# Stage 1 three-part q/k split shared between the Scalar and Vector engines, with reordered Vector work in the stage 1 prologue and loop

A Trainium2 kernel in raw Bass, reviewed for correctness before it was run.

## The reference

~~~python
import numpy as np
import jax
import jax.numpy as jnp
def _softmax(x, axis=-1):
    return jax.nn.softmax(x, axis=axis)
def _gelu(x):
    return jax.nn.gelu(x, approximate=True)
def _silu(x):
    return jax.nn.silu(x)
def _sigmoid(x):
    return jax.nn.sigmoid(x)
def _layernorm(x, axis=-1, eps=1e-05):
    m = jnp.mean(x, axis=axis, keepdims=True)
    v = jnp.var(x, axis=axis, keepdims=True)
    return (x - m) / jnp.sqrt(v + eps)
def _scatter_add(tgt, idx, src, axis=0):
    return tgt.at[idx].add(src)
def _segment_sum(src, seg, n):
    return jax.ops.segment_sum(src, seg, n)
kernel_name = 'mk_lm_tower_d1_tok_ids1024_r4_8da2a8'
def setup_inputs(seed: int=0):
    np.random.seed(seed)
    _w = jnp.asarray
    def _rec_inputs():
        import jax
        import jax.numpy as jnp
        _rk = jax.random.key(seed)
        x = jax.random.randint(jax.random.fold_in(_rk, 1), (16, 256), 0, 12564, jnp.int32)
        return x
    x = _rec_inputs()
    def _L0_tok_setup():
        import jax, jax.numpy as jnp
        import numpy as np
        NUM_EMB = 50257
        EMB_DIM = 256
        RANK = 8
        LORA_ALPHA = 8
        SCALING = LORA_ALPHA / RANK ** 0.5
        key = jax.random.key(seed)
        k1, k2, k3, k4 = jax.random.split(key, 4)
        x = jax.random.randint(k1, (8, 1024), 0, NUM_EMB, dtype=jnp.int64)
        weight = jax.random.normal(k2, (NUM_EMB, EMB_DIM), dtype=jnp.float32)
        bound = float(np.sqrt(3.0) * np.sqrt(2.0 / 6.0) / np.sqrt(RANK))
        lora_A = jax.random.uniform(k3, (NUM_EMB, RANK), dtype=jnp.float32, minval=-bound, maxval=bound)
        lora_B = jax.random.normal(k4, (RANK, EMB_DIM), dtype=jnp.float32) * 0.02
        return {'x': x, 'weight': weight, 'lora_A': lora_A, 'lora_B': lora_B}
    _L0_tok_all = _L0_tok_setup()
    _L0_tok_in = {k: v for k, v in _L0_tok_all.items() if k in ('weight', 'lora_A', 'lora_B')}
    del _L0_tok_all
    def _L0_attn_setup():
        import math
        import jax, jax.numpy as jnp
        import numpy as np
        B, T, C, H = (8, 256, 256, 16)
        HD = C // H
        key = jax.random.key(seed)
        ks = jax.random.split(key, 7)
        return {'x': jax.random.normal(ks[0], (B, T, C), dtype=jnp.float32), 'Wattn': jax.random.normal(ks[1], (C, 3 * C), dtype=jnp.float32) * 0.02, 'battn': jax.random.normal(ks[2], (3 * C,), dtype=jnp.float32) * 0.02, 'Wproj': jax.random.normal(ks[3], (C, C), dtype=jnp.float32) * 0.02, 'bproj': jax.random.normal(ks[4], (C,), dtype=jnp.float32) * 0.02, 'embk': jax.random.normal(ks[5], (T, HD), dtype=jnp.float32) * 0.02, 'embv': jax.random.normal(ks[6], (T, HD), dtype=jnp.float32) * 0.02}
    _L0_attn_all = _L0_attn_setup()
    _L0_attn_in = {k: v for k, v in _L0_attn_all.items() if k in ('Wattn', 'battn', 'Wproj', 'bproj', 'embk', 'embv')}
    del _L0_attn_all
    def _L0_ffn_setup():
        import jax, jax.numpy as jnp
        import numpy as np
        DIM = 256
        DEPTH = 7
        PAR = 8
        N_NODES = 2 ** (DEPTH + 1) - 1
        WIDTH = PAR * N_NODES
        key = jax.random.key(seed)
        k1, k2, k3, k4 = jax.random.split(key, 4)
        init_k = float(np.sqrt(1.0 / DIM))
        init_k2 = float(np.sqrt(1.0 / ((DEPTH + 1) * PAR)))
        oldx = jax.random.normal(k1, (4, 512, DIM), dtype=jnp.float32)
        W_in = jax.random.uniform(k2, (WIDTH, DIM), jnp.float32, -init_k, init_k)
        b_in = jax.random.uniform(k3, (WIDTH,), jnp.float32, -init_k, init_k)
        W_out = jax.random.uniform(k4, (DIM, WIDTH), jnp.float32, -init_k2, init_k2)
        return {'oldx': oldx, 'W_in': W_in, 'b_in': b_in, 'W_out': W_out}
    _L0_ffn_all = _L0_ffn_setup()
    _L0_ffn_in = {k: v for k, v in _L0_ffn_all.items() if k in ('W_in', 'b_in', 'W_out')}
    del _L0_ffn_all
    return {'x': x, 'L0_tok_weight': _L0_tok_in['weight'], 'L0_tok_lora_A': _L0_tok_in['lora_A'], 'L0_tok_lora_B': _L0_tok_in['lora_B'], 'L0_attn_Wattn': _L0_attn_in['Wattn'], 'L0_attn_battn': _L0_attn_in['battn'], 'L0_attn_Wproj': _L0_attn_in['Wproj'], 'L0_attn_bproj': _L0_attn_in['bproj'], 'L0_attn_embk': _L0_attn_in['embk'], 'L0_attn_embv': _L0_attn_in['embv'], 'L0_ffn_W_in': _L0_ffn_in['W_in'], 'L0_ffn_b_in': _L0_ffn_in['b_in'], 'L0_ffn_W_out': _L0_ffn_in['W_out']}
def reference(x, L0_tok_weight, L0_tok_lora_A, L0_tok_lora_B, L0_attn_Wattn, L0_attn_battn, L0_attn_Wproj, L0_attn_bproj, L0_attn_embk, L0_attn_embv, L0_ffn_W_in, L0_ffn_b_in, L0_ffn_W_out):
    import jax
    import jax.numpy as jnp
    def _L0_tok_ref(x, weight, lora_A, lora_B):
        import jax, jax.numpy as jnp
        import numpy as np
        NUM_EMB = 50257
        EMB_DIM = 256
        RANK = 8
        LORA_ALPHA = 8
        SCALING = LORA_ALPHA / RANK ** 0.5
        base_out = weight[x]
        lora_out = jnp.einsum('bsr,rd->bsd', lora_A[x], lora_B)
        return base_out + lora_out * SCALING
    def _L0_attn_ref(x, Wattn, battn, Wproj, bproj, embk, embv):
        import math
        import jax, jax.numpy as jnp
        import numpy as np
        B, T, C, H = (8, 256, 256, 16)
        HD = C // H
        b, t, c = x.shape
        qkv = x @ Wattn + battn
        q, k, v = jnp.split(qkv, 3, axis=-1)
        q = q.reshape(b, t, H, HD).transpose(0, 2, 1, 3)
        k = k.reshape(b, t, H, HD).transpose(0, 2, 1, 3)
        v = v.reshape(b, t, H, HD).transpose(0, 2, 1, 3)
        idx = jnp.arange(t)
        rel = jnp.tril(idx[:, None] - idx[None, :])
        rk = embk[rel]
        rv = embv[rel]
        scale = 1.0 / math.sqrt(HD)
        att1 = jnp.einsum('bhtd,bhsd->bhts', q, k) * scale
        att2 = jnp.einsum('bhtd,tsd->bhts', q, rk)
        att = att1 + att2
        causal = idx[None, :] <= idx[:, None]
        att = jnp.where(causal[None, None], att, -jnp.inf)
        att = jax.nn.softmax(att, axis=-1)
        y1 = jnp.einsum('bhts,bhsd->bhtd', att, v)
        y2 = jnp.einsum('bhts,tsd->bhtd', att, rv)
        y = (y1 + y2).transpose(0, 2, 1, 3).reshape(b, t, c)
        return y @ Wproj + bproj
    def _L0_ffn_ref(oldx, W_in, b_in, W_out):
        import jax, jax.numpy as jnp
        import numpy as np
        DIM = 256
        DEPTH = 7
        PAR = 8
        N_NODES = 2 ** (DEPTH + 1) - 1
        WIDTH = PAR * N_NODES
        x = oldx.reshape(-1, DIM)
        B = x.shape[0]
        logits = x @ W_in.T + b_in
        decisions = (logits > 0).astype(jnp.int32).reshape(B, PAR, N_NODES)
        acts = jax.nn.silu(logits).reshape(B, PAR, N_NODES)
        current = jnp.zeros((B, PAR), dtype=jnp.int32)
        dmap = jax.nn.one_hot(current, N_NODES, dtype=acts.dtype)
        for d in range(DEPTH):
            cur_platform = 2 ** d - 1
            next_platform = 2 ** (d + 1) - 1
            moves = jnp.take_along_axis(decisions, current[..., None], axis=2)[..., 0]
            current = (current - cur_platform) * 2 + moves + next_platform
            dmap = dmap + jax.nn.one_hot(current, N_NODES, dtype=acts.dtype)
        masked = acts * jax.lax.stop_gradient(dmap)
        out = masked.reshape(B, WIDTH) @ W_out.T
        return out.reshape(oldx.shape)
    h = _L0_tok_ref(x, L0_tok_weight, L0_tok_lora_A, L0_tok_lora_B)
    h = h + _L0_attn_ref(_layernorm(h, axis=-1), L0_attn_Wattn, L0_attn_battn, L0_attn_Wproj, L0_attn_bproj, L0_attn_embk, L0_attn_embv)
    h = h + _L0_ffn_ref(_layernorm(h, axis=-1), L0_ffn_W_in, L0_ffn_b_in, L0_ffn_W_out)
    return h
_drawn_inputs = setup_inputs
def setup_inputs(seed=0):
    import zlib
    import numpy as np
    out = dict(_drawn_inputs(seed))
    spreads = {}
    factors = {'L0_attn_embk': 36.657, 'L0_attn_embv': 8.0, 'L0_attn_battn': 2.667}
    for name, (base, spread) in spreads.items():
        noise = np.random.default_rng([zlib.crc32(name.encode()), seed]).standard_normal(out[name].shape)
        drawn = base * np.exp(spread * noise) if base else spread * noise
        out[name] = jnp.asarray(drawn.astype(out[name].dtype))
    for name, factor in factors.items():
        out[name] = (out[name] * factor).astype(out[name].dtype)
    return out
~~~

## The kernel before

This version passed the check below.

Parts that the change does not touch are left out, as marked.

~~~python
import math
import numpy as np
import concourse.bass as bass
from concourse import mybir
from contextlib import ExitStack
F32 = mybir.dt.float32
BF16 = mybir.dt.bfloat16
F32R = mybir.dt.float32r
U32 = mybir.dt.uint32
ALU = mybir.AluOpType
ACT = mybir.ActivationFunctionType
AX = mybir.AxisListType
P = 128
BATCH, T, C, H = 16, 256, 256, 16
HD = C // H
TOK = BATCH * T
G = 8
GT = TOK // G
TILES = GT // P
GB = GT // T
BH = GB * H
CM = C // P
RANK = 8
LORA_SCALE = 8 / math.sqrt(RANK)
QK_SCALE = 1 / math.sqrt(HD)
EPS = 1e-5
PAR, DEPTH = 8, 7
WT = 2 * PAR
Q_PARTS = (0, 0, 1, 1, 0, 2)
K_PARTS = (0, 1, 0, 1, 2, 0)
KS = len(Q_PARTS) * HD
MASK = -1e30
SPAN = T + P
BLOCK = 8
JC = 16
QT = T // 4
# ... lines 37 to 63 left out
def tower_kernel(nc, idx, tok_w, lora_a, lora_b, wattn, battn, vbias, wproj, bproj, embk_rev, embv_pad,
                 w_in, b_in, w_out, ident_in, tree_in, thr_in, out):
    ctx = ExitStack()
    with ctx:
        def sb(name, shape, dt=F32):
            return ctx.enter_context(nc.sbuf_tensor(name, shape, dt))
        def sem(name):
            return ctx.enter_context(nc.semaphore(name))
        def two(name):
            return [sem(f"{name}{n}") for n in range(2)]
        h_d = nc.dram_tensor("h_d", (TOK, C), F32, kind="Internal").ap()
        h2_d = nc.dram_tensor("h2_d", (TOK, C), F32, kind="Internal").ap()
        v_d = nc.dram_tensor("v_d", (TOK, C), F32, kind="Internal").ap()
        qk_d = nc.dram_tensor("qk_d", (2, 3, C, TOK), BF16, kind="Internal").ap()
        y1_d = nc.dram_tensor("y1_d", (C, TOK), F32, kind="Internal").ap()
        y2_d = nc.dram_tensor("y2_d", (C, TOK), F32, kind="Internal").ap()
        ps = ctx.enter_context(nc.psum_tensor("ps", [P, 8, 512], F32))
        def rows(dram, g):
            return dram[bass.ds(g * GT, GT), :].rearrange("(i p) c -> p i c", p=P)
        ident = sb("ident", [P, P])
        small = sb("small", [P, 32])
        consts = sem("consts")
        kb_ready = sem("kb_ready")
        psum_clear = sem("psum_clear")
        CONSTS = 16 * 5
# ... lines 89 to 93 left out
        def sb1(name, shape, dt=F32):
            return stage1.enter_context(nc.sbuf_tensor(name, shape, dt))
# ... lines 96 to 98 left out
        var_ready, std_ready, xn_ready, x_transposed, xt_ready = (sem(n) for n in ("var_ready", "std_ready", "xn_ready", "x_transposed", "xt_ready"))
        qk_full, qk_copied, qk_rest, qk_part2, qk_part3 = (sem(n) for n in ("qk_full", "qk_copied", "qk_rest", "qk_part2", "qk_part3"))
        v_full, v_copied, wa_rounded, wa_split, xt_rounded = (sem(n) for n in ("v_full", "v_copied", "wa_rounded", "wa_split", "xt_rounded"))
        h_stored, v_stored, parts_stored = two("h_stored"), two("v_stored"), [sem(f"parts_stored{n}") for n in range(4)]
        dve_chain, ek_chain = sem("dve_chain"), sem("ek_chain")
        wa = sb1("wa", [P, CM, 3 * C])
# ... lines 105 to 116 left out
        xt_lo = [sb1(f"xt_lo{n}", [P, CM, GT], F32R) for n in range(2)]
        x32 = [sb1(f"x32_{n}", [P, GT]) for n in range(4)]
        rest = [sb1(f"rest{n}", [P, GT]) for n in range(2)]
        parts = [sb1(f"parts{n}", [P, 3, GT], BF16) for n in range(4)]
        v_out = [sb1(f"v_out{n}", [P, TILES, C]) for n in range(2)]
        stage1_stored = [(h_stored, 16 * G // 2), (v_stored, 16 * G // 2), (parts_stored, 16 * G)]
        LN_LINKS = 7
        def layer_norm(dve, call, src, st, mvt, lnt, dst, variance, std, done, chain, between=lambda: None):
            n = [call * LN_LINKS]
            def link(ins):
# ... lines 127 to 136 left out
            nc.vector.tensor_scalar(lnt[:, 0, :], mvt[:, :, 1], EPS, None, ALU.add).then_inc(variance, 1)
            between()
            dve.wait_ge(std, call + 1)
            link(nc.vector.reciprocal(lnt[:, 2, :], lnt[:, 1, :]))
# ... lines 141 to 144 left out
            for i in range(TILES):
                ins = nc.vector.tensor_scalar(dst[:, i, :], src[:, i, :], mvt[:, i, 0:1], lnt[:, 2, i:i + 1],
                                              ALU.subtract, ALU.mult)
            link_last = ins
            link_last.then_inc(done, 1)
        stage1.close()
        stage2 = ExitStack()
        def sb2(name, shape, dt=F32):
            return stage2.enter_context(nc.sbuf_tensor(name, shape, dt))
# ... lines 154 to 185 left out
        A_USES = SPAN // JC
        ROUND_AT = 21
# ... lines 188 to 190 left out
        A_ORDER = [n for c in range(4) for n in range(c, A_USES, 4)]
        A_AT = {6 + k: k for k in range(A_USES)}
        BACK_AT, YT_AT, PROJ_AT = (22, 23), (25, 26), (28, 30)
        COPIES = [0 if x < 4 or x >= BH - 3 else 1 for x in range(BH)]
# ... lines 195 to 199 left out
        def a_bank(g, k):
            return k % 2 if first(g) else 1
        def y2_bank(g, c):
            return 1 if last(g) and c % 2 == 1 else 7
        def tail_bank(g):
            return 0 if last(g) else 7
        def lagged(g, par, s, lag):
            if s >= lag:
                return [] if beyond(g) else [(g, par, s - lag)]
            return [] if first(g) else [(g - 1, 1 - par, s - lag + BH)]
        stage2.close()
        stage3 = ExitStack()
        def sb3(name, shape, dt=F32):
            return stage3.enter_context(nc.sbuf_tensor(name, shape, dt))
        wo_hi = sb3("wo_hi", [P, WT, C], F32R)
        raw = ExitStack()
        wi = raw.enter_context(nc.sbuf_tensor("wi", [P, CM, WT * P], F32))
        wo = raw.enter_context(nc.sbuf_tensor("wo", [P, WT, C], F32))
# ... lines 218 to 248 left out
        TAIL_BACK_AT, TAIL_YT_AT, TAIL_PROJ_AT = (2, 3), (4, 5), (6, 7)
        block = ctx.enter_context(nc.Block())
        def start_q(eng, g, par):
            for n, p in enumerate(Q_PARTS):
                src = qk_d[0, p, :, bass.ds(g * GT, GT)].rearrange("(h d) t -> d h t", d=HD)
                dst = q_stack[par][n * HD:(n + 1) * HD, :, :]
                eng.dma_start(dst.rearrange("d (h b) t -> d h (b t)", h=H), src).then_inc(q_loaded[par], 16)
        def start_v(eng, g, par):
            eng.dma_start(v_in[par][:], rows(v_d, g)).then_inc(v_loaded[par], 16)
        def start_k(eng, g, part):
            for n, p in enumerate(K_PARTS):
                src = qk_d[1, p, part * C // 2:(part + 1) * C // 2, bass.ds(g * GT, GT)].rearrange("(h d) t -> d h t", d=HD)
                dst = k_stack[n * HD:(n + 1) * HD, part * BH // 2:(part + 1) * BH // 2, :]
                eng.dma_start(dst.rearrange("d (h b) t -> d h (b t)", h=H // 2), src).then_inc(k_loaded[part], 16)
        @block.sync
        def _(sp):
            sp.dma_start(idx_sb[:], idx).then_inc(idx_loaded, 16)
            sp.dma_start(ident[:], ident_in).then_inc(consts, 16)
            sp.dma_start(small[:, 0:6], battn).then_inc(consts, 16)
            sp.dma_start(small[:, 8:8 + WT], b_in).then_inc(consts, 16)
            sp.dma_start(small[:, 24:26], thr_in).then_inc(consts, 16)
            sp.dma_start(lb[:], lora_b).then_inc(consts, 16)
            sp.dma_start(wa[:], wattn.rearrange("(m p) n -> p m n", p=P)).then_inc(w_loaded, 16)
# ... lines 272 to 276 left out
            def store_qkv(g, half, par):
                for u in range(4):
                    sp.wait_ge(qk_part3, 4 * g + u + 1)
                    apart(sp, sp_waited)
                    dst = qk_d[u // 2, :, (u % 2) * P:(u % 2 + 1) * P, bass.ds(g * GT, GT)]
                    sp.dma_start(dst.rearrange("n p t -> p n t"), parts[u][:]).then_inc(parts_stored[u], 16)
                sp.wait_ge(v_copied, 2 * (g + 1))
                apart(sp, sp_waited)
                sp.dma_start(rows(v_d, g), v_out[par][:]).then_inc(v_stored[par], 16)
            def body1(g, half, par):
                if not beyond(g + 2):
                    store_h(g + 2, half + 1, par)
                if last(g):
                    for s in parts_stored:
                        sp.wait_ge(s, 16)
                    sp.wait_ge(v_stored[0], 16)
# ... lines 293 to 320 left out
            def store_y(g):
                sp.wait_ge(y1_copied, 4 * (g + 1))
                apart(sp, sp_waited)
                for q in range(4):
                    dst = y1_d.rearrange("(a q d) t -> q d a t", q=4, d=HD)[q][:, :, bass.ds(g * GT, GT)]
                    sp.dma_start(dst, y1s[32 * q:32 * q + HD, :, :]).then_inc(y1_stored, 16)
                sp.wait_ge(y2_copied, 4 * (g + 1))
                apart(sp, sp_waited)
                for q in range(4):
                    for b in range(GB):
                        dst = y2_d.rearrange("(h d) t -> d h t", d=HD)[:, :, bass.ds(g * GT + b * T + q * QT, QT)]
                        src = y2s[32 * q:32 * q + HD, :, :].rearrange("p (h b) t -> p b h t", b=GB)[:, b]
                        sp.dma_start(dst, src).then_inc(y2_stored, 16)
                sp.wait_ge(y1_stored, 64 * (g + 1))
                apart(sp, sp_waited)
# ... lines 336 to 367 left out
            def last2(g, half, par):
# ... lines 369 to 376 left out
                store_y(g)
            groups(sp, lambda: None, body2, last2)
            def store(g, half, par):
                sp.wait_ge(out_ready, g + 1)
                apart(sp, sp_waited)
                sp.dma_start(rows(out, g), o3[par][:]).then_inc(out_stored[par], 16)
            def body3(g, half, par):
                if first(g):
# ... lines 385 to 387 left out
                    sp.wait_ge(h2_stored, 16 * G)
                else:
                    load_h(g + 1, 1 - par)
                store(g, half, par)
            groups(sp, lambda: None, body3, store)
            for s in out_stored:
                sp.wait_ge(s, 16 * G // 2)
# ... lines 395 to 400 left out
                nc.gpsimd.tensor_copy(idx_g[par][:], idx_sb[:, bass.ds(g * TILES, TILES)]).then_inc(idx_ready, 1)
                pool.wait_ge(idx_ready, g + 1)
                apart(pool, pool_waited)
                for i in range(TILES):
                    off = bass.IndirectOffsetOnAxis(ap=idx_g[par][:, i:i + 1].bitcast(U32), axis=0)
                    pool.indirect_dma_start(staged[par][:, i, :], None, tok_w, off).then_inc(gathered[par], 16)
                    pool.indirect_dma_start(staged_a[par][:, i, :], None, lora_a, off).then_inc(gathered[par], 16)
            gather(0, 0, 0)
            gather(1, 0, 1)
            with pool.Fori(0, 3) as i:
                gather(i * 2 + 2, i + 1, 0)
                gather(i * 2 + 3, i + 1, 1)
            pool.wait_ge(gathered[1], 32 * TILES * G // 2)
            for n in range(2):
                nc.gpsimd.memset(q_stack[n][KS:KS + 1, :, :], 1.0).then_inc(ones_ready, 1)
            nc.gpsimd.memset(r_stack[0:KS, T:SPAN], 0.0).then_inc(ones_ready, 1)
            nc.gpsimd.memset(r_stack[KS:KS + 1, 0:T], 0.0).then_inc(ones_ready, 1)
            nc.gpsimd.memset(r_stack[KS:KS + 1, T:SPAN], MASK).then_inc(ones_ready, 1)
            pool.wait_ge(ek_split, 1)
            for n, part in enumerate(K_PARTS):
                pool.dma_start(r_stack[n * HD:(n + 1) * HD, 0:T], ekp[:, part, :]).then_inc(ek_stacked, 16)
            def tail(g):
                pool.wait_ge(yc_loaded, 32 * (g + 1))
                nc.gpsimd.tensor_tensor(y1c[:], y1c[:], y2c[:], ALU.add).then_inc(y_summed, 1)
                pool.wait_ge(h_loaded, 16 * (g + 1))
                for a in range(2):
                    pool.wait_ge(proj_ready, 2 * g + a + 1)
                    rows_a = slice(2 * a, 2 * a + 2)
                    nc.gpsimd.tensor_tensor(hin[:, rows_a], hin[:, rows_a], yn[:, rows_a], ALU.add).then_inc(h2_ready, 1)
            tail(0)
            with pool.Fori(0, 3) as i:
                tail(i * 2 + 1)
                tail(i * 2 + 2)
            tail(G - 1)
        @block.scalar
        def _(act):
            def copy_at(g):
                act.wait_ge(a_transposed, g + 1)
                nc.scalar.activation(at[:], ps[0:RANK, 0, :], ACT.Copy).then_inc(at_copied, 1)
            def root1(g):
                act.wait_ge(var_ready, g + 1)
                nc.scalar.activation(ln[:, 1, :], ln[:, 0, :], ACT.Sqrt).then_inc(std_ready, 1)
            def round_xt(g, par):
                act.wait_ge(x_transposed, g + 1)
                nc.scalar.activation(xt_hi[par][:], ps[:, 3:5, :], ACT.Copy).then_inc(xt_rounded, 1)
            def back1(g, u0, u1):
                for u in range(u0, u1):
                    act.wait_ge(qk_full, 4 * g + u + 1)
                    need(act, qk_part3, 4 * g + u - 3)
                    need(act, parts_stored[u], 16 * g)
                    bias = small[:, u:u + 1] if u < 2 else small[:, 4 + u:5 + u]
                    for dst in (x32[u][:], parts[u][:, 0, :]):
                        ins = nc.scalar.activation(dst, ps[:, 5 + u % 2, :], ACT.Identity, bias=bias,
                                                   scale=1.0 if u < 2 else QK_SCALE)
                    ins.then_inc(qk_copied, 1)
            def first1():
                copy_at(0)
                root1(0)
                copy_at(1)
                round_xt(0, 0)
                root1(1)
            def body1(g, half, par):
                if not beyond(g + 1):
                    round_xt(g + 1, 1 - par)
                if not beyond(g + 2):
                    copy_at(g + 2)
                back1(g, 0, 2)
                if not beyond(g + 2):
                    root1(g + 2)
                back1(g, 2, 4)
            act.wait_ge(consts, CONSTS)
            act.wait_ge(kb_ready, 1)
            act.wait_ge(w_loaded, 32)
            nc.scalar.activation(wa_hi[:], wa[:], ACT.Copy).then_inc(wa_rounded, 1)
            deep_groups(act, first1, body1)
            def copy_att2(g, half, par, k):
                n = A_ORDER[k]
                if k % (A_USES // 4) == 0:
                    need(act, y2_full, 4 * (g - 2) + n + 1)
                act.wait_ge(att2_full, A_USES * g + k + 1)
                nc.scalar.activation(att[par][:, :, n * JC:(n + 1) * JC],
                                     ps[:, a_bank(g, k), :].rearrange("p (j x) -> p x j", x=BH), ACT.Copy).then_inc(att2_copied, 1)
            def exps(g, half, par, x):
                act.wait_ge(max_ready, BH * g + x + 1)
                need(act, pt_full, BH * g + x - 1)
                sc, pr = ps[:, 2 + x % 2, :], probs[x % 2]
                h, b = x // GB, x % GB
                nc.scalar.activation(pr[:, 0:P], sc[:, 0:P], ACT.Exp, bias=neg_max[:, x, 0:1],
                                     accum_out=sums[par][:, h, b, 0:1])
                nc.scalar.activation(pr[:, P:SPAN], sc[:, P:SPAN], ACT.Exp, bias=neg_max[:, x, 1:2],
                                     accum_out=sums[par][:, h, b, 1:2]).then_inc(exp_done, 1)
            def copy_pt(g, half, par, x):
                act.wait_ge(pt_full, BH * g + x + 1)
                nc.scalar.activation(att[par][:, x, :], ps[:, 4 + x % 2, 0:SPAN], ACT.Copy).then_inc(pt_copied[0], 1)
            def copy_y1(g, nb):
                act.wait_ge(y1_full, 4 * g + nb + 1)
                need(act, y1_stored, 64 * g)
                nc.scalar.activation(y1s[:, nb, :], ps[:, 6, :], ACT.Copy).then_inc(y1_copied, 1)
            def tail_yt(g, m):
                act.wait_ge(yt_full, 2 * g + m + 1)
                nc.scalar.activation(yt[:, m, :], ps[:, tail_bank(g), :], ACT.Copy).then_inc(yt_copied, 1)
            def y1_done(g, s):
                if s >= 13 and (s - 13) % BLOCK == 0:
                    copy_y1(g, (s - 13) // BLOCK)
                if s == 5 and not first(g):
                    copy_y1(g - 1, 3)
            def pairs(g, par, s):
                for gg, pp, x in lagged(g, par, s, 2):
                    exps(gg, 0, pp, x)
                for gg, pp, x in lagged(g, par, s, 3):
                    if COPIES[x] == 0:
                        copy_pt(gg, 0, pp, x)
            def attention(g, half, par, following):
                for s in range(BH):
                    if not first(g) and s - 1 in YT_AT:
# ... lines 516 to 524 left out
            def first2():
                for s, count in ((qk_full, 4 * G), (v_copied, 2 * G), (xt_ready, G), (h_stored[0], 8 * G), (h_stored[1], 8 * G)):
                    act.wait_ge(s, count)
                for n in range(A_USES):
# ... lines 529 to 537 left out
            def round_w(p):
                cols = slice(2 * P * p, 2 * P * (p + 1))
                nc.scalar.activation(wi_hi[:, :, cols], wi[:, :, cols], ACT.Copy)
                nc.scalar.activation(wo_hi[:, 2 * p:2 * p + 2, :], wo[:, 2 * p:2 * p + 2, :], ACT.Copy).then_inc(w_hi, 1)
            groups(act, first2, lambda g, half, par: attention(g, half, par, True), last2)
            def root3(g):
                act.wait_ge(var3, g + 1)
                nc.scalar.activation(ln3[:, 1, :], ln3[:, 0, :], ACT.Sqrt).then_inc(std3, 1)
            def copy_x3(g, par):
                act.wait_ge(x3_transposed, g + 1)
                nc.scalar.activation(x_hi[par][:], ps[:, 0:2, :], ACT.Copy).then_inc(x_rounded, 1)
            def silus(g, p):
                for m in range(2):
                    if m == 0:
                        act.wait_ge(dec_ready, PAR * g + p + 1)
                    else:
                        act.wait_ge(logit_full, WT * g + 2 * p + 2)
                    need(act, masked_ready, WT * g + 2 * (p - 2) + m + 1)
                    nc.scalar.activation(acts[p % 2][m][:], ps[:, 2 + m, :], ACT.Silu,
                                         bias=small[:, 8 + 2 * p + m:9 + 2 * p + m]).then_inc(acts_ready, 1)
            def high(g, p):
                for m in range(2):
                    act.wait_ge(masked_ready, WT * g + 2 * p + m + 1)
                    need(act, ffn_full, PAR * g + p - 1)
                    nc.scalar.activation(m_hi[p % 2][m][:], masked[p % 2][m][:], ACT.Copy).then_inc(hi_ready, 1)
            def first3():
                root3(0)
                copy_x3(0, 0)
            def trees(g, half, par, following):
                for p in range(PAR + 1):
                    if first(g) and p in TAIL_YT_AT:
                        tail_yt(G - 1, TAIL_YT_AT.index(p))
                    if p < PAR:
                        silus(g, p)
                    if p >= 1:
                        high(g, p - 1)
                    if p == 3 and following:
                        root3(g + 1)
                    if p == 7 and following:
                        copy_x3(g + 1, 1 - par)
            groups(act, first3, lambda g, half, par: trees(g, half, par, True),
                   lambda g, half, par: trees(g, half, par, False))
        @block.vector
        def _(dve):
            nc.vector.memset(ps[:, 6:8, :], 0.0).then_inc(psum_clear, 1)
            dve.wait_ge(consts, CONSTS)
            nc.vector.tensor_scalar(small[:, 6:8], small[:, 2:4], QK_SCALE, None, ALU.mult).then_inc(kb_ready, 1)
            dve.wait_ge(ek_loaded, 16)
            links = [0]
            def link(ins):
                links[0] += 1
                ins.then_inc(ek_chain, 1)
                dve.wait_ge(ek_chain, links[0])
            link(nc.vector.tensor_copy(ekp[:, 0, :], ek[:, 0, :]))
            link(nc.vector.tensor_tensor(ek[:, 1, :], ek[:, 0, :], ekp[:, 0, :], ALU.subtract))
            link(nc.vector.tensor_copy(ekp[:, 1, :], ek[:, 1, :]))
            nc.vector.tensor_tensor(ekp[:, 2, :], ek[:, 1, :], ekp[:, 1, :], ALU.subtract).then_inc(ek_split, 1)
            def front1(g, half, par, between=lambda: None):
                dve.wait_ge(gathered[par], 32 * TILES * (half + 1))
                dve.wait_ge(lora_ready, g + 1)
                need(dve, h_stored[par], 16 * half)
                for m in range(2):
                    ins = nc.vector.scalar_tensor_tensor(
                        h_new[par][:, 2 * m:2 * m + 2, :], ps[:, 1 + m, :].rearrange("p (i c) -> p i c", i=2), LORA_SCALE,
                        staged[par][:, 2 * m:2 * m + 2, :], ALU.mult, ALU.add)
                ins.then_inc(h_made, 1)
                dve.wait_ge(h_made, g + 1)
                need(dve, x_transposed, g)
                layer_norm(dve, g, h_new[par], stats, mv, ln, xn, var_ready, std_ready, xn_ready, dve_chain,
                           between)
            def back1(g, half, par, u0, u1):
                for u in range(u0, u1):
                    dve.wait_ge(qk_copied, 4 * g + u + 1)
                    nc.vector.tensor_tensor(rest[u % 2][:], x32[u][:], parts[u][:, 0, :], ALU.subtract).then_inc(qk_rest, 1)
                    dve.wait_ge(qk_rest, 4 * g + u + 1)
                    nc.vector.tensor_copy(parts[u][:, 1, :], rest[u % 2][:]).then_inc(qk_part2, 1)
                    dve.wait_ge(qk_part2, 4 * g + u + 1)
                    nc.vector.tensor_tensor(parts[u][:, 2, :], rest[u % 2][:], parts[u][:, 1, :], ALU.subtract).then_inc(qk_part3, 1)
            def low_xt(g, par):
                dve.wait_ge(xt_rounded, g + 1)
                nc.vector.tensor_tensor(xt_lo[par][:], ps[:, 3:5, :], xt_hi[par][:].bitcast(F32), ALU.subtract).then_inc(xt_ready, 1)
            def back1_v(g, half, par, m):
                dve.wait_ge(v_full, 2 * g + m + 1)
                nc.vector.tensor_tensor(v_out[par][:, 2 * m:2 * m + 2, :], ps[:, 7, :].rearrange("p (i c) -> p i c", i=2),
                                            vb[:, :].unsqueeze(1).to_broadcast([P, 2, C]), ALU.add).then_inc(v_copied, 1)
            def first1():
                front1(0, 0, 0)
                dve.wait_ge(wa_rounded, 1)
                nc.vector.tensor_tensor(wa_lo[:], wa[:], wa_hi[:].bitcast(F32), ALU.subtract).then_inc(wa_split, 1)
                low_xt(0, 0)
                front1(1, 0, 1)
            def body1(g, half, par):
                if not beyond(g + 1):
                    low_xt(g + 1, 1 - par)
                back1_v(g, half, par, 0)
                back1(g, half, par, 0, 1)
                if not beyond(g + 2):
                    front1(g + 2, half + 1, par, lambda: back1(g, half, par, 1, 2))
                else:
                    back1(g, half, par, 1, 2)
                back1_v(g, half, par, 1)
                back1(g, half, par, 2, 4)
                if not beyond(g + 1):
                    need(dve, v_stored[1 - par], 16 * (half + par))
            dve.wait_ge(w_loaded, 32)
            dve.wait_ge(psum_clear, 1)
            deep_groups(dve, first1, body1)
            def add(g, half, par, x):
                dve.wait_ge(att1_full, BH * g + x + 1)
                if x == 0:
                    dve.wait_ge(att2_copied, A_USES * (g + 1))
                row = att[par][:, x, :]
                nc.vector.tensor_tensor(row, ps[:, 0, 0:SPAN], row, ALU.add).then_inc(scores_ready, 1)
            def maxima(g, half, par, x):
                dve.wait_ge(st_full, BH * g + x + 1)
                nc.vector.tensor_reduce(neg_max[:, x, :], ps[:, 2 + x % 2, 0:SPAN].rearrange("p (n s) -> p n s", n=3),
                                        AX.X, ALU.max, negate=True).then_inc(maxes, 1)
                dve.wait_ge(maxes, BH * g + x + 1)
                nc.vector.tensor_tensor(neg_max[:, x, 1:2], neg_max[:, x, 1:2], neg_max[:, x, 2:3], ALU.min).then_inc(max_ready, 1)
            def copy_pt(g, half, par, x):
                dve.wait_ge(pt_full, BH * g + x + 1)
                nc.vector.tensor_copy(att[par][:, x, :], ps[:, 4 + x % 2, 0:SPAN]).then_inc(pt_copied[1], 1)
            def copy_y2(g, c):
                dve.wait_ge(y2_full, 4 * g + c + 1)
                need(dve, y2_stored, 128 * g)
                nc.vector.tensor_copy(y2s[:, :, c * JC:(c + 1) * JC],
                                      ps[:, y2_bank(g, c), :].rearrange("p (j x) -> p x j", x=BH)).then_inc(y2_copied, 1)
            def tail_norm(g, par, a):
                if a == 0:
                    flat = sums[par][:].rearrange("p h b j -> p (h b j)")
                    need(dve, h2_ready, 2 * g)
                    nc.vector.reciprocal(flat, flat).then_inc(inv_ready, 1)
                    dve.wait_ge(inv_ready, g + 1)
                dve.wait_ge(y_back, 2 * g + a + 1)
                for j in range(2):
                    ins = nc.vector.tensor_tensor(
                        yn[:, 2 * a + j, :].rearrange("p (h d) -> p h d", h=H),
                        ps[:, tail_bank(g), j * C:(j + 1) * C].rearrange("p (h d) -> p h d", h=H),
                        sums[par][:, :, a, j:j + 1].to_broadcast([P, H, HD]), ALU.mult)
                ins.then_inc(yn_ready, 1)
            def tail_proj(g, a):
                dve.wait_ge(proj_full, 2 * g + a + 1)
                nc.vector.tensor_tensor(yn[:, 2 * a:2 * a + 2, :], ps[:, tail_bank(g), :].rearrange("p (i c) -> p i c", i=2),
                                        bp[:, :].unsqueeze(1).to_broadcast([P, 2, C]), ALU.add).then_inc(proj_ready, 1)
            def pairs(g, par, s):
                for gg, pp, x in lagged(g, par, s, 1):
                    maxima(gg, 0, pp, x)
# ... lines 685 to 698 left out
            def last2(g, half, par):
# ... lines 700 to 702 left out
                for p in range(PAR):
                    cols = slice(2 * P * p, 2 * P * (p + 1))
                    dve.wait_ge(w_hi, p + 1)
                    nc.vector.tensor_tensor(wi_lo[:, :, cols], wi[:, :, cols], wi_hi[:, :, cols].bitcast(F32), ALU.subtract)
                    nc.vector.tensor_tensor(wo_lo[:, 2 * p:2 * p + 2, :], wo[:, 2 * p:2 * p + 2, :],
                                            wo_hi[:, 2 * p:2 * p + 2, :].bitcast(F32), ALU.subtract).then_inc(w_split, 1)
                    if p % 2 == 1:
                        copy_y2(g, p // 2)
            dve.wait_ge(w2_loaded, 48)
            groups(dve, lambda: None, attention, last2)
            def front3(g, half, par):
                dve.wait_ge(h3_loaded[par], 16 * (half + 1))
                need(dve, x3_transposed, g)
                layer_norm(dve, g, h3[par], stats3, mv3, ln3, xn3, var3, std3, xn3_ready, chain3)
            def decide(g, p):
                dve.wait_ge(logit_full, WT * g + 2 * p + 1)
                need(dve, reach_full, WT * g + 2 * (p - 1))
                b = small[:, 8 + 2 * p:9 + 2 * p]
                nc.vector.tensor_scalar(dec[p % 2][:], ps[:, 2, :], b, 0.0, ALU.add, ALU.is_gt).then_inc(dec_ready, 1)
            def mask(g, p):
                for m in range(2):
                    dve.wait_ge(reach_full, WT * g + 2 * p + m + 1)
                    dve.wait_ge(acts_ready, WT * g + 2 * p + m + 1)
                    need(dve, lo_ready, WT * g + 2 * (p - 2) + m + 1)
                    nc.vector.scalar_tensor_tensor(masked[p % 2][m][:], ps[:, 4 + m, :], small[:, 24 + m:25 + m],
                                                   acts[p % 2][m][:], ALU.is_ge, ALU.mult).then_inc(masked_ready, 1)
            def low(g, p):
                for m in range(2):
                    dve.wait_ge(hi_ready, WT * g + 2 * p + m + 1)
                    need(dve, ffn_full, PAR * g + p - 1)
                    nc.vector.tensor_tensor(m_lo[p % 2][m][:], masked[p % 2][m][:], m_hi[p % 2][m][:].bitcast(F32),
                                            ALU.subtract).then_inc(lo_ready, 1)
            def low_x3(g, par):
                dve.wait_ge(x_rounded, g + 1)
                nc.vector.tensor_tensor(x_lo[par][:], ps[:, 0:2, :], x_hi[par][:].bitcast(F32), ALU.subtract).then_inc(xt3_ready, 1)
            def finish(g, half, par):
                dve.wait_ge(ffn_full, PAR * (g + 1))
# ... lines 740 to 762 left out
            def first3():
# ... lines 764 to 767 left out
                nc.vector.tensor_copy(tree[:], treef[:]).then_inc(tree_ready, 1)
            groups(dve, first3, lambda g, half, par: trees(g, half, par, True),
                   lambda g, half, par: trees(g, half, par, False))
        @block.tensor
        def _(pe):
# ... lines 773 to 788 left out
            def front1_x(g, half, par):
# ... lines 790 to 794 left out
                ins.then_inc(x_transposed, 1)
            def qk(g, half, par, u0, u1):
                for u in range(u0, u1):
                    need(pe, qk_copied, 4 * g + u - 1)
                    terms = [(a, b, m) for m in range(CM) for a, b in ((wa_hi, xt_hi), (wa_lo, xt_hi), (wa_hi, xt_lo))]
                    for n, (a, b, m) in enumerate(terms):
                        ins = nc.tensor.matmul(ps[:, 5 + u % 2, :], a[:, m, u * P:(u + 1) * P], b[par][:, m, :],
                                               start=(n == 0), stop=(n == len(terms) - 1))
                    ins.then_inc(qk_full, 1)
            def value(g, half, par, a):
                need(pe, v_copied, 2 * g + a)
# ... lines 806 to 834 left out
            def relative_keys(g, half, par, k):
                if k == 0:
                    pe.wait_ge(q_loaded[par], 16 * len(Q_PARTS) * (half + 1))
                if first(g):
                    need(pe, att2_copied, k - 1)
                else:
                    pe.wait_ge(att2_copied, A_USES * g + k)
                for j in range(JC):
                    col = A_ORDER[k] * JC + j
                    u = col if col < T else col - T
                    t = col if col < T else col - P
                    ins = nc.tensor.matmul(ps[:, a_bank(g, k), j * BH:(j + 1) * BH], r_stack[:, T - 1 - u:T - 1 - u + P],
                                           q_stack[par][:, :, t], start=True, stop=True)
# ... lines 848 to 885 left out
            def relative_values(g, par, j0, j1):
                for n in range(j0, j1):
# ... lines 888 to 892 left out
                    elif j == 0:
                        pe.wait_ge(y2_copied, 4 * g + c - (1 if last(g) else 0))
                    for q in range(4):
                        t = q * QT + n
# ... lines 897 to 904 left out
            def tail_back(g, a):
                if a == 0:
                    pe.wait_ge(y_summed, g + 1)
                    pe.wait_ge(y2_copied, 4 * (g + 1))
                else:
                    pe.wait_ge(yn_ready, 2 * g + 1)
                for j in range(2):
# ... lines 912 to 915 left out
            def tail_yt(g, m):
                if m == 0:
                    pe.wait_ge(yn_ready, 2 * (g + 1))
                else:
                    pe.wait_ge(yt_copied, 2 * g + 1)
                for i in range(TILES):
                    ins = nc.tensor.transpose(ps[:, tail_bank(g), i * P:(i + 1) * P], yn[:, i, m * P:(m + 1) * P], ident[:])
                ins.then_inc(yt_full, 1)
            def tail_proj(g, a):
                if a == 0:
                    pe.wait_ge(yt_copied, 2 * (g + 1))
                else:
                    pe.wait_ge(proj_ready, 2 * g + 1)
                for i in range(2):
# ... lines 930 to 934 left out
            def attention(g, half, par, following):
                for s in range(BH):
# ... lines 937 to 943 left out
                    for gg, pp, x in lagged(g, par, s, 5):
                        values(gg, half if s >= 5 else None, pp, x)
                    if not first(g) and s in Y2_AT:
                        relative_values(g - 1, 1 - par, *Y2_AT[s])
# ... lines 948 to 964 left out
            pe.wait_ge(ek_stacked, 16 * len(K_PARTS))
            groups(pe, first2, lambda g, half, par: attention(g, half, par, True), last2)
            def front3(g, half, par):
                pe.wait_ge(xn3_ready, g + 1)
# ... lines 969 to 1005 left out
            def trees(g, half, par, following):
                pe.wait_ge(xt3_ready, g + 1)
                for p in range(PAR + 3):
# ... lines 1009 to 1018 left out
                    if p == 7 and following:
                        if first(g):
                            pe.wait_ge(proj_ready, 2 * G)
                        front3(g + 1, half, 1 - par)
            groups(pe, lambda: front3(0, 0, 0), lambda g, half, par: trees(g, half, par, True),
                   lambda g, half, par: trees(g, half, par, False))
def tree_constants():
    tree, turns = np.zeros((P, 2 * P), np.float32), np.zeros((2 * P,), np.float32)
    for n in range(2 ** (DEPTH + 1) - 1):
        col = n if n < P - 1 else n + 1
        at = n
        while at:
# ... lines 1031 to 1035 left out
def kernel(x, L0_tok_weight, L0_tok_lora_A, L0_tok_lora_B, L0_attn_Wattn, L0_attn_battn, L0_attn_Wproj,
# ... lines 1037 to 1067 left out
    args = [nc.dram_tensor(k, v.shape, mybir.dt.from_np(v.dtype), kind="ExternalInput").ap() for k, v in arrays.items()]
    out = nc.dram_tensor("out", (TOK, C), F32, kind="ExternalOutput").ap()
# ... lines 1070 to 1073 left out
~~~

## The change

Stage 1 stores q and k as three bf16 parts, and the Vector engine previously did the first subtraction, the bf16 copy and the second subtraction for every unit. The change moves the middle copy to the Scalar engine as `second_part`, handing over through `qk_rest` and `qk_part2`. The Vector engine keeps `rest_of` and `third_part`, interleaved with the next layer norm and across units so that neither engine idles on the round trip. In the prologue, the low half of `wa` is made before the first layer norm, because its inputs are ready earlier.

~~~diff
--- before.py
+++ after.py
@@ -442,18 +442,20 @@
                 nc.scalar.activation(ln[:, 1, :], ln[:, 0, :], ACT.Sqrt).then_inc(std_ready, 1)
             def round_xt(g, par):
                 act.wait_ge(x_transposed, g + 1)
                 nc.scalar.activation(xt_hi[par][:], ps[:, 3:5, :], ACT.Copy).then_inc(xt_rounded, 1)
-            def back1(g, u0, u1):
-                for u in range(u0, u1):
-                    act.wait_ge(qk_full, 4 * g + u + 1)
-                    need(act, qk_part3, 4 * g + u - 3)
-                    need(act, parts_stored[u], 16 * g)
-                    bias = small[:, u:u + 1] if u < 2 else small[:, 4 + u:5 + u]
-                    for dst in (x32[u][:], parts[u][:, 0, :]):
-                        ins = nc.scalar.activation(dst, ps[:, 5 + u % 2, :], ACT.Identity, bias=bias,
-                                                   scale=1.0 if u < 2 else QK_SCALE)
-                    ins.then_inc(qk_copied, 1)
+            def copy_qk(g, u):
+                act.wait_ge(qk_full, 4 * g + u + 1)
+                need(act, qk_part3, 4 * g + u - 3)
+                need(act, parts_stored[u], 16 * g)
+                bias = small[:, u:u + 1] if u < 2 else small[:, 4 + u:5 + u]
+                for dst in (x32[u][:], parts[u][:, 0, :]):
+                    ins = nc.scalar.activation(dst, ps[:, 5 + u % 2, :], ACT.Identity, bias=bias,
+                                               scale=1.0 if u < 2 else QK_SCALE)
+                ins.then_inc(qk_copied, 1)
+            def second_part(g, u):
+                act.wait_ge(qk_rest, 4 * g + u + 1)
+                nc.scalar.activation(parts[u][:, 1, :], rest[u % 2][:], ACT.Copy).then_inc(qk_part2, 1)
             def first1():
                 copy_at(0)
                 root1(0)
                 copy_at(1)
@@ -463,12 +465,17 @@
                 if not beyond(g + 1):
                     round_xt(g + 1, 1 - par)
                 if not beyond(g + 2):
                     copy_at(g + 2)
-                back1(g, 0, 2)
+                copy_qk(g, 0)
+                second_part(g, 0)
+                copy_qk(g, 1)
                 if not beyond(g + 2):
                     root1(g + 2)
-                back1(g, 2, 4)
+                second_part(g, 1)
+                for u in range(2, 4):
+                    copy_qk(g, u)
+                    second_part(g, u)
             act.wait_ge(consts, CONSTS)
             act.wait_ge(kb_ready, 1)
             act.wait_ge(w_loaded, 32)
             nc.scalar.activation(wa_hi[:], wa[:], ACT.Copy).then_inc(wa_rounded, 1)
@@ -604,40 +611,45 @@
                 dve.wait_ge(h_made, g + 1)
                 need(dve, x_transposed, g)
                 layer_norm(dve, g, h_new[par], stats, mv, ln, xn, var_ready, std_ready, xn_ready, dve_chain,
                            between)
-            def back1(g, half, par, u0, u1):
-                for u in range(u0, u1):
-                    dve.wait_ge(qk_copied, 4 * g + u + 1)
-                    nc.vector.tensor_tensor(rest[u % 2][:], x32[u][:], parts[u][:, 0, :], ALU.subtract).then_inc(qk_rest, 1)
-                    dve.wait_ge(qk_rest, 4 * g + u + 1)
-                    nc.vector.tensor_copy(parts[u][:, 1, :], rest[u % 2][:]).then_inc(qk_part2, 1)
-                    dve.wait_ge(qk_part2, 4 * g + u + 1)
-                    nc.vector.tensor_tensor(parts[u][:, 2, :], rest[u % 2][:], parts[u][:, 1, :], ALU.subtract).then_inc(qk_part3, 1)
+            def rest_of(g, u):
+                dve.wait_ge(qk_copied, 4 * g + u + 1)
+                nc.vector.tensor_tensor(rest[u % 2][:], x32[u][:], parts[u][:, 0, :], ALU.subtract).then_inc(qk_rest, 1)
+            def third_part(g, u):
+                dve.wait_ge(qk_part2, 4 * g + u + 1)
+                nc.vector.tensor_tensor(parts[u][:, 2, :], rest[u % 2][:], parts[u][:, 1, :], ALU.subtract).then_inc(qk_part3, 1)
             def low_xt(g, par):
                 dve.wait_ge(xt_rounded, g + 1)
                 nc.vector.tensor_tensor(xt_lo[par][:], ps[:, 3:5, :], xt_hi[par][:].bitcast(F32), ALU.subtract).then_inc(xt_ready, 1)
             def back1_v(g, half, par, m):
                 dve.wait_ge(v_full, 2 * g + m + 1)
                 nc.vector.tensor_tensor(v_out[par][:, 2 * m:2 * m + 2, :], ps[:, 7, :].rearrange("p (i c) -> p i c", i=2),
                                             vb[:, :].unsqueeze(1).to_broadcast([P, 2, C]), ALU.add).then_inc(v_copied, 1)
             def first1():
-                front1(0, 0, 0)
                 dve.wait_ge(wa_rounded, 1)
                 nc.vector.tensor_tensor(wa_lo[:], wa[:], wa_hi[:].bitcast(F32), ALU.subtract).then_inc(wa_split, 1)
+                front1(0, 0, 0)
                 low_xt(0, 0)
                 front1(1, 0, 1)
             def body1(g, half, par):
                 if not beyond(g + 1):
                     low_xt(g + 1, 1 - par)
                 back1_v(g, half, par, 0)
-                back1(g, half, par, 0, 1)
+                rest_of(g, 0)
+                def between():
+                    third_part(g, 0)
+                    rest_of(g, 1)
                 if not beyond(g + 2):
-                    front1(g + 2, half + 1, par, lambda: back1(g, half, par, 1, 2))
+                    front1(g + 2, half + 1, par, between)
                 else:
-                    back1(g, half, par, 1, 2)
+                    between()
+                third_part(g, 1)
                 back1_v(g, half, par, 1)
-                back1(g, half, par, 2, 4)
+                rest_of(g, 2)
+                rest_of(g, 3)
+                third_part(g, 2)
+                third_part(g, 3)
                 if not beyond(g + 1):
                     need(dve, v_stored[1 - par], 16 * (half + par))
             dve.wait_ge(w_loaded, 32)
             dve.wait_ge(psum_clear, 1)
~~~

## The check

The check is the build for the chip, then a run in the instruction-level simulator with its race detector on. The run must end, and the outputs must be finite and agree with the reference within bounds. The ways it can end:

A. it passes
B. a data race: two accesses to the same memory (SBUF, PSUM or DRAM) that nothing orders, a PSUM bank conflict among them
C. a semaphore race: a wait that different increments can meet, or an increment or clear that is not ordered with a wait and can change what the wait sees
D. deadlock or hang: instructions wait on each other for ever, whether the build finds the cycle, the simulator stops, or the run times out
E. NaN or inf turns up in an output or on the way
F. wrong values: finite, but they differ from the reference by more than the check allows
G. a read of memory that was never written or still holds another tile's data, or an access out of bounds
H. the build refuses the kernel: no space, an operand or instruction that the hardware rules do not allow, or a check of the builder such as low-precision accumulation
I. the chip stops the program with an error

## The review, before the run

**Handshake, one unit.**
- `rest_of` waits `qk_copied >= 4g+u+1`, writes `rest[u % 2]` and raises `qk_rest`.
- `second_part` waits `qk_rest >= 4g+u+1`, writes `parts[u][:, 1, :]` and raises `qk_part2`.
- `third_part` waits `qk_part2 >= 4g+u+1`. That orders its read of part 1 and, through the Scalar engine, its read of `rest` written by its own engine.
- Each semaphore has one incrementing engine, in order u = 0..3, four per group and 32 in all. No wait can be met by the wrong unit.

**Reuse of `rest` against the Scalar reader.**
- `rest_of(g,2)` follows `third_part(g,0)`, and `rest_of(g,3)` follows `third_part(g,1)`.
- `rest_of(g+1,0)` and `rest_of(g+1,1)` follow `third_part(g,2)` and `third_part(g,3)`.
- Each of those `third_part` calls has already waited for the Scalar read of that buffer. Safe.

**Reuse of `rest` against the Vector reader.**
- `rest_of(g,3)` waits `qk_copied` 4g+4. The Scalar engine reaches that only after `second_part(g,2)`, hence after `rest_of(g,2)`, which follows `third_part(g,1)`. Ordered.
- `third_part(g,2)` reads `rest[0]` and `rest_of(g+1,0)` overwrites it. The newest Vector instruction that the waits between them reach back to is `rest_of(g,3)`.
- Only program order on the in-order Vector queue separates this read from the later write. `third_part(g,3)`, `low_xt` and `back1_v` lie between them.
- The Trainium skill's "VectorE: DVE Perf Modes" describes the same-engine hazard as a read after a write. This is a write after a read, so it should hold.
- The old code's self-waits on `qk_rest` covered this pair, so it is the first place to look if the detector complains.

**Reuse of `parts` and `x32`.**
- `copy_qk` still waits `qk_part3` 4g+u-3, which is `third_part(g-1,u)`, and `parts_stored[u]` 16g. `second_part` follows it on the same engine, so overwriting part 1 is covered.
- The store waits `qk_part3` 4g+u+1, which now implies the Scalar write of part 1 through `qk_part2`.

**Deadlock, g with a successor.**
- Scalar order is copy 0, second 0, copy 1, `root1(g+2)`, second 1, copy 2, second 2, copy 3, second 3.
- Vector order is rest 0, front up to the variance increment, third 0, rest 1, wait for std, third 1, `back1_v`, rest 2, rest 3, third 2, third 3.
- `root1` needs the variance, raised before `between()`. `third_part(g,0)` needs second 0, which precedes `root1`. `rest_of(g,1)` needs copy 1, which also precedes `root1`. No cycle.
- For g = 6 and 7, `between()` is called directly and there is no `root1`. The chain closes.

**Deadlock through the Tensor engine.**
- Copy 1 now waits for rest 0, which follows `back1_v(g, half, par, 0)` and so needs `value(g,0)`.
- `qk` for u = 3 waits `qk_copied` 4g+2. A cycle needs `value(g,0)` issued after unit 3. That order is not shown, but the split `u0, u1` ranges and the Vector engine's early first value copy argue against it.

**Prologue.** `wa_rounded` comes from a Scalar copy that depends only on constants and weights, so waiting before `front1(0)` cannot block. `wa_split` still follows the Vector wait on `psum_clear`, so banks 6 and 7 stay ordered against the memset.

**PSUM.** Bank owners and waits are unchanged. `second_part` is SBUF to SBUF.

**Stage change.** All parts must be stored before `stage1_done` is raised, and the Scalar engine waits for it before stage 2 writes over `rest`, which covers the final `rest` accesses.

**Numerics and build.** The copy is fp32 to bf16 on [P, 512]. `third_part` subtracts the value actually stored, so any rounding difference is carried into part 3. Every byte read has been written. No new allocations.

**Least trust:** `third_part(g,2)` against `rest_of(g+1,0)` on `rest[0]`, then the hidden Tensor order.

Chances: A 67%, B 19%, C 2%, D 8%, E 0.5%, F 1.5%, G 0.5%, H 1%, I 0.5%.

Forecast: A

## The result

The version failed with a data race.

~~~text
RaceCondition: Single-core race (core 0)
WRITE(rest0) without proper synchronization with prior op READ(rest0) which is DVE instruction #78, but this WRITE is only synchronized with DVE instructions through #77.
Prior Instruction I-3089 : DVE TensorTensor wait:S[qk_part2]>=3 out=[dt.bfloat16@parts2_set+1024:[[1536, 128], [1, 512]]] in=[dt.float32@rest0_set:[[512, 128], [1, 512]], dt.bfloat16@parts2_set+512:[[1536, 128], [1, 512]]] op=AluOpType.subtract  update:S[qk_part3]++1
Current Instruction I-3097 : DVE TensorTensor wait:S[qk_copied]>=5 out=[dt.float32@rest0_set:[[512, 128], [1, 512]]] in=[dt.float32@x32_0_set:[[512, 128], [1, 512]], dt.bfloat16@parts0_set:[[1536, 128], [1, 512]]] op=AluOpType.subtract  update:S[qk_rest]++1
~~~

## The repair

A later version passed the same check. Against the failing version:

~~~diff
--- before.py
+++ after.py
@@ -608,18 +608,19 @@
                         h_new[par][:, 2 * m:2 * m + 2, :], ps[:, 1 + m, :].rearrange("p (i c) -> p i c", i=2), LORA_SCALE,
                         staged[par][:, 2 * m:2 * m + 2, :], ALU.mult, ALU.add)
                 ins.then_inc(h_made, 1)
                 dve.wait_ge(h_made, g + 1)
                 need(dve, x_transposed, g)
                 layer_norm(dve, g, h_new[par], stats, mv, ln, xn, var_ready, std_ready, xn_ready, dve_chain,
                            between)
             def rest_of(g, u):
                 dve.wait_ge(qk_copied, 4 * g + u + 1)
+                need(dve, qk_part3, 4 * g + u - 1)
                 nc.vector.tensor_tensor(rest[u % 2][:], x32[u][:], parts[u][:, 0, :], ALU.subtract).then_inc(qk_rest, 1)
             def third_part(g, u):
                 dve.wait_ge(qk_part2, 4 * g + u + 1)
                 nc.vector.tensor_tensor(parts[u][:, 2, :], rest[u % 2][:], parts[u][:, 1, :], ALU.subtract).then_inc(qk_part3, 1)
             def low_xt(g, par):
                 dve.wait_ge(xt_rounded, g + 1)
                 nc.vector.tensor_tensor(xt_lo[par][:], ps[:, 3:5, :], xt_hi[par][:].bitcast(F32), ALU.subtract).then_inc(xt_ready, 1)
             def back1_v(g, half, par, m):
                 dve.wait_ge(v_full, 2 * g + m + 1)
~~~

## Why

The fault is a write-after-read on `rest[0]` at the boundary between two groups, both accesses on the Vector engine.

**The pair.** The prior instruction waits `S[qk_part2]>=3`. In `third_part` the wait is `4 * g + u + 1`, so this is g = 0, u = 2, which fits `parts2_set` and `rest0_set`. The current instruction waits `S[qk_copied]>=5`. In `rest_of` that is g = 1, u = 0, which fits `x32_0_set` and `parts0_set`. So `third_part(0, 2)` reads `rest[0]` and `rest_of(1, 0)` overwrites it.

**What the write is known to follow.** The new group tail is:

~~~
rest_of(g, 2)
rest_of(g, 3)
third_part(g, 2)
third_part(g, 3)
~~~

- `qk_copied` reaches 5 after `copy_qk(1, 0)` on the Scalar engine. That follows `second_part(0, 3)`, which waited `qk_rest` 4, raised by `rest_of(0, 3)`.
- `rest_of(0, 3)` is the Vector instruction just before `third_part(0, 2)` in code order. This fits the report: synchronized through #77, with the read at #78.
- `copy_qk(1, 0)` also needs `qk_part3` at 4 + 0 - 3 = 1, and `parts_stored[0]`, whose store waited `qk_part3` 1. Both reach only `third_part(0, 0)`.
- `third_part(0, 3)` waits `qk_part2` 4, which again leads back only to `rest_of(0, 3)`.

No printed wait reaches `third_part(0, 2)`, and the report's "only synchronized with DVE instructions through #77" shows that none in the lines left out, such as the Tensor engine's order behind `qk_full`, does either. Program order on one queue is all that is left, and the detector does not count it.

**Why the old version passed.** It finished unit 2 before starting unit 3. Unit 3's self-waits on `qk_rest` and `qk_part2` then observed Vector instructions later than unit 2's last read.

**Other pairs, by reading.** `rest_of(g+1, 1)` is covered. `copy_qk(g+1, 1)` follows `second_part(g+1, 0)`, which waited for `rest_of(g+1, 0)`, and that comes after `third_part(g, 3)`. Inside a group, u = 2 and u = 3 are covered by similar chains. The crossing into u = 0 is the open one, and it recurs at each group boundary by the same arithmetic.

**The repair.** One line does it: `need(dve, qk_part3, 4 * g + u - 1)`. At g = 1, u = 0 it asks for 3, and the third increment of `qk_part3` is the one on `third_part(0, 2)`. In general it names the unit two earlier, the last reader of the same `rest[u % 2]`.

The wait cannot block for ever, because that reader precedes it on the same engine. It is a real completion wait, so it establishes the order and does more than silence the report. The repaired version passed. For u = 1, 2 and 3 the line repeats an order that the chains above already give.

The move of the middle copy to the Scalar engine and the reordered prologue stay in the repaired version, so neither is faulty in itself. The body of `need` is not printed; its use at zero or negative counts is taken from its other calls. Whether a wait on `u == 0` alone would pass is not run.

## On a chip

Nothing shown says a chip would give wrong data here. The Trainium skill's "TensorE: Matmul & The Clock Gate" calls the VectorE queue strict FIFO, and by the code three Vector operations lie between the reported read and its overwrite, so harm looks unlikely. The same-engine hazard measured in "VectorE: DVE Perf Modes" is a read after a write; no page measures this write after a read.

## The review in hindsight

The review found the exact pair, `third_part(g,2)` against `rest_of(g+1,0)` on `rest[0]`. It traced the waits back to `rest_of(g,3)` correctly, noted that the old self-waits had covered the pair, and named it as the place of least trust. It still forecast A and gave B 19%.

The step that went wrong is: "This is a write after a read, so it should hold." It answered what the hardware would probably do, while the check includes a race detector. The forecast leaned, without a check, on program order on one engine counting as synchronization.

The printed code argued against that. In stage 3, `mask` writes `masked` on the Vector engine only after `need(dve, lo_ready, WT * g + 2 * (p - 2) + m + 1)`, and `lo_ready` is raised by `low`, a Vector instruction that reads the same buffer. That is a same-engine wait before a write over an earlier read. With no such wait for `rest`, the review's own finding that "Only program order" separates the pair pointed to B.

## What to carry to other kernels

When work moves from one engine to another, list the self-waits that disappear and every buffer they ordered, reuse across the loop boundary included. For each reuse, find the newest instruction of the reading engine that the writer's waits prove complete, and compare it with the last reader. Under this race detector a write after a read, both on the Vector engine, needed a semaphore path too; program order did not count. Here, interleaving two units (rest, rest, third, third) moved the last read of `rest[0]` past the instruction that the handshake proves.
